# A change to a kernel

A Trainium2 kernel in raw Bass. Each change is traced through the code before it is run; then its result is given, and at the end why.

## The inputs

The reference program's inputs, by name, type and shape:

~~~text
x: float32 [4, 1024, 256]
ctx_2048: float32 [4, 77, 512]
mask_BxS2_ik0: int32 [4, 77]
L0_attn_Wq: float32 [256, 256]
L0_attn_bq: float32 [256]
L0_attn_Wk: float32 [256, 256]
L0_attn_bk: float32 [256]
L0_attn_Wv: float32 [256, 256]
L0_attn_bv: float32 [256]
L0_attn_Wo: float32 [256, 256]
L0_attn_bo: float32 [256]
L0_attn_ln_g: float32 [256]
L0_attn_ln_b: float32 [256]
L0_xattn_b: float32 [1]
L0_ffn_router_w: float32 [256, 8]
L0_ffn_up_w: float32 [8, 256, 1024]
L0_ffn_down_w: float32 [8, 1024, 256]
~~~

## The kernel

This version passes the check below. Parts that the changes do not touch are left out, as marked.

~~~python
from contextlib import ExitStack
import concourse.bass as bass
from concourse import mybir
F32 = mybir.dt.float32
F16 = mybir.dt.float16
BF16 = mybir.dt.bfloat16
I32 = mybir.dt.int32
# ... lines 8 to 14 stand in the diff
TB = N // P
NT = B * TB
LH, LD = 16, 16
HPC = P // LD
XH, XD = 8, 32
XPC = P // XD
KEYS = 77
CTX = 2 * C
EXP, TOPK, HID = 8, 4, 1024
HC = HID // P
SLOTS = 256
SB = SLOTS // P
# ... lines 27 to 30 left out
ROWS = B * N + TRASH
FLAT = XH * KEYS
FCH = -(-FLAT // P)
ROW = 2 * C + 2 * EXP
# ... lines 35 to 43 stand in the diff
TRANS_BATCH = 7 * TB
SMALL_SETUP = CC
SMALL_BATCH = CC + 2 + CC + 4 * TB
SPAN = [(c * P // KEYS, -(-min((c + 1) * P, FLAT) // KEYS)) for c in range(FCH)]
SPAN_MAX = max(b - a for a, b in SPAN)
SEGMENTS = [(c, max(c * P, h * KEYS) - c * P, h, max(c * P, h * KEYS) - h * KEYS,
             min((c + 1) * P, (h + 1) * KEYS) - max(c * P, h * KEYS))
            for c in range(FCH) for h in range(*SPAN[c])]
# ... lines 52 to 60 left out
def layer_kernel(nc, x, ctx, mask, Wq, bq, Wk, bk, Wv, bv, Wo, bo, ln_g, ln_b, xb, router, up, down, out):
    rows = nc.dram_tensor("token_rows", [ROWS, ROW // 2], F32, kind="Internal").ap()
    acc = nc.dram_tensor("token_sums", [ROWS, C], F32, kind="Internal").ap()
    with ExitStack() as all_:
        def keep(name, shape, dt):
            return all_.enter_context(nc.sbuf_tensor(name, shape, dt))
        k = {
            "wu": keep("w_up", [P, EXP, 2, CC, HID], F16),
            "wd": keep("w_down", [P, EXP, 2, HC, C], F16),
# ... lines 70 to 88 left out
def attention(nc, k, rows, acc, x, ctx, mask, Wq, bq, Wk, bk, Wv, bv, Wo, bo, ln_g, ln_b, xb, router, up, down):
    st = ExitStack()
    with st:
        def sb(name, shape, dt=F32):
            return st.enter_context(nc.sbuf_tensor(name, shape, dt))
        def ps(name, shape, dt=F32):
            return st.enter_context(nc.psum_tensor(name, shape, dt))
        def sem(name):
            return st.enter_context(nc.semaphore(name))
# ... lines 98 to 104 left out
        W8 = sb("W8", [P, 2048])
# ... lines 106 to 115 left out
        vx = sb("vx", [P, FCH, SPAN_MAX, XD + 1])
# ... lines 117 to 121 left out
        pT = sb("pT", [P, 2, FCH, P])
# ... lines 123 to 140 left out
        le = sb("le", [P, TB, EXP])
        both = pr[:, :, :, :].rearrange("p r h k -> p (r h k)")[:, 0:2 * TB * EXP * EXP].rearrange(
            "p (r t e j) -> p r t e j", r=2, t=TB, e=EXP)
        cmpa, cmpb = both[:, 0], both[:, 1]
# ... lines 145 to 151 stand in the diff
        wsc = sb("wsc", [P, 1])
        trans = [ps(f"trans{i}", [P, 4, P]) for i in range(2)]
        small = [ps(f"small{i}", [P, 512]) for i in range(2)]
        big = [ps(f"big{i}", [P, 1024]) for i in range(2)]
# ... lines 156 to 158 left out
        setup_loaded, setup_loaded2 = sem("setup_loaded"), sem("setup_loaded2")
        consts, zeros_ready = sem("consts"), sem("zeros_ready")
        x_loaded, ctx_loaded, mask_loaded, w_loaded = sem("x_loaded"), sem("ctx_loaded"), sem("mask_loaded"), sem("w_loaded")
        rows_stored, acc_stored = sem("rows_stored"), sem("acc_stored")
        trans_ready, trans_copied = sem("trans_ready"), sem("trans_copied")
        small_ready, small_free = sem("small_ready"), sem("small_free")
        lnbb_ready, woT_ready = sem("lnbb_ready"), sem("woT_ready")
        vx_loaded, mask_ready, pool_step = sem("vx_loaded"), sem("mask_ready"), sem("pool_step")
        qkv_ready, qk_ready, v_ready = sem("qkv_ready"), sem("qk_ready"), sem("v_ready")
        qm_ready, qs_ready, qe_ready, kmx_ready = sem("qm_ready"), sem("qs_ready"), sem("qe_ready"), sem("kmx_ready")
        km2_ready, kdiag_ready, ks_ready, ke_ready = sem("km2_ready"), sem("kdiag_ready"), sem("ks_ready"), sem("ke_ready")
        rst_ready = sem("rst_ready")
        rden_ready, o_ready = sem("rden_ready"), sem("o_ready")
        xc_ready = sem("xc_ready")
        stat_ready, mv_ready, ve_ready, rstd_ready = sem("stat_ready"), sem("mv_ready"), sem("ve_ready"), sem("rstd_ready")
        z_ready, x1_ready = sem("z_ready"), sem("x1_ready")
        lg_ready, xm_ready, xmb_ready, s_ready, p_ready = sem("lg_ready"), sem("xm_ready"), sem("xmb_ready"), sem("s_ready"), sem("p_ready")
# ... lines 176 to 183 stand in the diff
        acc_out = acc[0:B * N, :].rearrange("(b t p) c -> b p t c", p=P, t=TB)
        up_in = up.rearrange("e (c p) h -> e p c h", p=P)
        down_in = down.rearrange("e (c p) d -> e p c d", p=P)
        def lone(eng):
            eng.sem_inc(passed[eng], 1)
        def one(ap, b):
            a = ap[bass.ds(b, 1)]
# ... lines 191 to 195 left out
        def _(sp):
            for w, mat in enumerate((Wq, Wk, Wv, Wo)):
                sp.dma_start(w_nat[:, w, :, :], mat.rearrange("(o p) c -> p o c", p=P)).then_inc(setup_loaded, 16)
            for w, vec in enumerate((bq, bk, bv)):
                sp.dma_start(bias[:, w * C:(w + 1) * C], vec.partition_broadcast(P)).then_inc(setup_loaded2, 16)
            sp.dma_start(cvec[:, :], bo.partition_broadcast(P)).then_inc(setup_loaded2, 16)
            sp.dma_start(bcol[:, :], xb.partition_broadcast(P)).then_inc(setup_loaded2, 16)
            sp.dma_start(gb[:, 0, :], ln_g.rearrange("(c p) -> p c", p=P), allow_slow_non_contiguous=True).then_inc(setup_loaded2, 16)
            sp.dma_start(gb[:, 1, :], ln_b.rearrange("(c p) -> p c", p=P), allow_slow_non_contiguous=True).then_inc(setup_loaded2, 16)
            sp.dma_start(rw[:, :, :], router.rearrange("(c p) e -> p c e", p=P)).then_inc(setup_loaded2, 16)
            sp.dma_start(ctx_sb[:, :], ctx[0, :, 0:C]).then_inc(ctx_loaded, 16)
            sp.dma_start(mint[:, :], mask[0:1, :]).then_inc(mask_loaded, 16)
            sp.dma_start(W8[:, :].rearrange("p (c h) -> p c h", c=CC), up_in[0]).then_inc(w_loaded, 16)
            def load_values(of_batch):
                for c, p, h, key, n in SEGMENTS:
                    sp.dma_start(vx[p:p + n, c, h - SPAN[c][0], 0:XD], of_batch[key:key + n, C + h * XD:C + (h + 1) * XD]).then_inc(vx_loaded, 16)
            sp.wait_ge(consts, CONST_STEPS)
            load_values(ctx[0])
            sp.wait_ge(zeros_ready, 2)
            for j in range(SB):
                sp.dma_start(rows[B * N + j * P:B * N + (j + 1) * P, :], zero16).then_inc(rows_stored, 16)
                sp.dma_start(acc[B * N + j * P:B * N + (j + 1) * P, :], zero32).then_inc(acc_stored, 16)
# ... lines 218 to 224 stand in the diff
            def store(b):
                sp.wait_ge(x2_ready, TB * b + TB)
                sp.dma_start(acc_out[b] if isinstance(b, int) else one(acc_out, b), Q[:, :, :]).then_inc(acc_stored, 16)
                sp.wait_ge(hi_ready, TB * b + TB)
                sp.wait_ge(lo_ready, TB * b + TB)
                sp.wait_ge(gates_ready, b + 1)
# ... lines 231 to 243 stand in the diff
                next_piece(B - 1, q)
            store(B - 1)
            sp.wait_ge(acc_stored, 16 * (SB + B))
            sp.wait_ge(rows_stored, 16 * (SB + B))
        @block.gpsimd
        def _(pool):
            steps = [0]
            def done(ins):
                steps[0] += 1
                ins.then_inc(consts, 1)
                pool.wait_ge(consts, steps[0])
            done(pool.memset(ident[:, :], 0.0))
            done(pool.affine_select(out=ident[:, :], in_=ident[:, :], compare_op=ALU.not_equal, fill=1.0,
                                    base=0, pattern=[[-1, P]], channel_multiplier=1))
            done(pool.memset(ones[:, :], 1.0))
# ... lines 259 to 264 stand in the diff
            for c, (h0, h1) in enumerate(SPAN):
                col = vx[:, c, 0:h1 - h0, XD]
                done(pool.memset(col, 1.0))
                done(pool.affine_select(out=col, in_=col, compare_op=ALU.is_ge, fill=0.0, base=c * P - h0 * KEYS,
# ... lines 269 to 276 left out
                                        base=d - 1, pattern=[[d, heads]], channel_multiplier=-1))
            for c in range(CC):
                done(pool.tensor_copy(state[:, c, P:P + HPC], bsel[:, :]))
            done(pool.memset(lower[:, :, :], 1.0))
# ... lines 281 to 290 stand in the diff
                lone(pool)
                pool.tensor_scalar(ve[:, kind, i:i + 1], mv[:, kind, i, 1:2], LN_EPS, None, ALU.add).then_inc(ve_ready, 1)
                pool.wait_ge(ve_ready, n)
                pool.tensor_tensor(rstd[:, kind, i:i + 1], ve[:, kind, i:i + 1], nhalf[:, 0:1], ALU.pow).then_inc(rstd_ready, 1)
            with pool.Fori(0, B) as b:
                pool.wait_ge(mask_loaded, 16 * b + 16)
                lone(pool)
                pool.tensor_scalar(mrow[:, :], mint[:, :], -1.0, 1.0, ALU.mult, ALU.add).then_inc(pool_step, 1)
                pool.wait_ge(pool_step, 1 + b)
                lone(pool)
                for h in range(XPC):
                    ins = pool.tensor_scalar(mbf[:, h, :], mrow[:, :], MASKED, None, ALU.mult)
                ins.then_inc(mask_ready, 1)
                for i in range(TB):
                    if i == 0:
# ... lines 306 to 319 stand in the diff
                        pool.tensor_tensor(Q[:, i, :].rearrange("p (c d) -> p c d", c=CC), Q[:, i, :].rearrange("p (c d) -> p c d", c=CC),
# ... lines 321 to 326 stand in the diff
                for o in range(CC):
                    use = w * CC + o
                    act.wait_ge(trans_ready, use + 1)
                    dst = wqkv[:, :, w * C + o * P:w * C + (o + 1) * P] if w < 3 else woT[:, :, o * P:(o + 1) * P]
                    act.activation(dst, trans[use % 2][:, 0:CC, :], ACT.Copy).then_inc(trans_copied, 1)
            def copy_stage(b, stage, i, scale=1.0):
                s = trans_use(stage, i)
                act.wait_ge(trans_ready, TRANS_SETUP + TRANS_BATCH * b + s + 1)
                act.activation(tT[:, i % 2, :, :], trans[s % 2][:, 0:CC, :], ACT.Copy, scale=scale).then_inc(trans_copied, 1)
            def copy_probs(b, part, j):
                s = 3 * TB + CROSS[part, j]
# ... lines 338 to 349 stand in the diff
                        copy_stage(b, 0, i)
# ... lines 351 to 357 stand in the diff
                        act.wait_ge(ks_ready, b + 1)
# ... lines 359 to 375 stand in the diff
                        copy_probs(b, "pb", i - 3)
                    if 2 <= i < TB + 2:
                        act.wait_ge(s_ready, TB * b + i - 1)
                        act.activation(pr[:, (i - 2) % 2, :, :], pr[:, (i - 2) % 2, :, :], ACT.Exp).then_inc(p_ready, 1)
                for i in range(TB):
                    copy_stage(b, 4, i)
                    act.activation(XR[:, i, 0:C], Q[:, i, :], ACT.Copy, scale=XSCALE).then_inc(hi_ready, 1)
# ... lines 383 to 385 left out
        def _(dve):
# ... lines 387 to 390 left out
            dve.wait_ge(consts, CONST_STEPS)
            for c in range(CC):
                dve.tensor_scalar(kdiag[:, c, :], ones[:, :], gb[:, 1, c:c + 1], None, ALU.mult).then_inc(lnbb_ready, 1)
            for c in range(CC):
                dve.wait_ge(small_ready, c + 1)
# ... lines 396 to 409 stand in the diff
                dve.tensor_copy(at, wcl[:, :])
# ... lines 411 to 422 stand in the diff
                dve.wait_ge(stat_ready, n + 1)
                lone(dve)
                dve.bn_aggr(mv[:, kind, i, :], stat[:, i % 2, :]).then_inc(mv_ready, 1)
            def norm(b, kind, i, tile, ready):
                dve.wait_ge(rstd_ready, 3 * TB * b + TB * kind + i + 1)
                dve.tensor_scalar(tile, tile, mv[:, kind, i, 0:1], rstd[:, kind, i:i + 1], ALU.subtract, ALU.mult).then_inc(ready, 1)
            with dve.Fori(0, B) as b:
                for c in range(CC):
                    kt = small_wait(b, c)
                    dve.tensor_tensor(kbd[:, c, :, :], kt[:, 0:KEYS].unsqueeze(1).to_broadcast([P, XPC, KEYS]),
                                      hsel[:, :].unsqueeze(2).to_broadcast([P, XPC, KEYS]), ALU.mult).then_inc(small_free, 1)
                dve.wait_ge(rows_stored, 16 * (SB + b))
# ... lines 435 to 444 stand in the diff
                    dve.tensor_tensor(K[:, i, :], src[:, C:2 * C], bias[:, C:2 * C], ALU.add).then_inc(qk_ready, 1)
                    dve.tensor_tensor(V[:, i, :, 0:P], src[:, 2 * C:3 * C].rearrange("p (c d) -> p c d", c=CC),
                                      bias[:, 2 * C:3 * C].rearrange("p (c d) -> p c d", c=CC), ALU.add).then_inc(v_ready, 1)
                    q3 = Q[:, i, :].rearrange("p (h d) -> p h d", h=LH)
                    dve.wait_ge(qk_ready, 2 * n + 2)
                    dve.tensor_reduce(qm[:, i % 2, :], q3, AX_X, ALU.max).then_inc(qm_ready, 1)
                    if i == 0:
                        dve.tensor_copy(kmx[:, :], K[:, 0, :]).then_inc(kmx_ready, 1)
                    else:
                        dve.wait_ge(kmx_ready, n)
# ... lines 455 to 462 stand in the diff
                for c in range(CC):
                    dve.tensor_scalar(kdiag[:, c, :], ident[:, :], km2[:, c:c + 1], None, ALU.mult).then_inc(kdiag_ready, 1)
                kb = small_wait(b, CC + 1)
                for g in range(2):
# ... lines 467 to 473 stand in the diff
                    dve.wait_ge(rst_ready, CC * b + c + 1)
                    dve.scalar_tensor_tensor(out=state[:, c, 0:P].rearrange("p (h d) -> p h d", h=HPC),
                                             in0=sp_[:, 0:P].rearrange("p (h d) -> p h d", h=HPC), scalar=rst[:, c:c + 1],
                                             in1=bsel[:, :].unsqueeze(2).to_broadcast([P, HPC, LD]),
                                             op0=ALU.mult, op1=ALU.mult).then_inc(small_free, 1)
                for i in range(TB + 1):
                    if i < TB:
# ... lines 481 to 486 left out
                        dve.tensor_tensor(K[:, i, :].rearrange("p (c h d) -> p c h d", c=CC, h=HPC),
                                          o[:, :, 0:P].rearrange("p c (h d) -> p c h d", h=HPC),
                                          rd.unsqueeze(3).to_broadcast([P, CC, HPC, LD]), ALU.mult).then_inc(small_free, 1)
                        dve.wait_ge(small_free, SMALL_SETUP + SMALL_BATCH * b + s + 1)
# ... lines 491 to 503 stand in the diff
                        dve.wait_ge(xc_ready, n + 1)
                        dve.tensor_tensor(V[:, i, :, 0:P], y[:, 0:C].rearrange("p (c d) -> p c d", c=CC),
                                          X[:, i, :].rearrange("p (c d) -> p c d", c=CC), ALU.add).then_inc(small_free, 1)
                        dve.wait_ge(small_free, SMALL_SETUP + SMALL_BATCH * b + 2 * CC + 2 + TB + i + 1)
                        stats_src = V[:, i, :, 0:P]
                        dve.bn_stats(stat[:, i % 2, :], stats_src).then_inc(stat_ready, 1)
                        dve.wait_ge(stat_ready, 3 * TB * b + TB + i + 1)
                        lone(dve)
                        dve.bn_aggr(mv[:, 1, i, :], stat[:, i % 2, :]).then_inc(mv_ready, 1)
# ... lines 513 to 524 stand in the diff
                        dve.wait_ge(lg_ready, n + 1)
                        dve.tensor_reduce(xm[:, i % 2, :], lg, AX_X, ALU.max).then_inc(xm_ready, 1)
                        dve.wait_ge(xm_ready, n + 1)
                        dve.tensor_scalar(xmb[:, i % 2, :], xm[:, i % 2, :], bcol[:, 0:1], None, ALU.add).then_inc(xmb_ready, 1)
                        dve.wait_ge(xmb_ready, n + 1)
                        dve.scalar_tensor_tensor(out=pr[:, i % 2, :, :], in0=lg, scalar=bcol[:, 0:1],
                                                 in1=xmb[:, i % 2, :].unsqueeze(2).to_broadcast([P, XH, KEYS]),
                                                 op0=ALU.add, op1=ALU.subtract).then_inc(s_ready, 1)
                    j = i - 3
                    if j >= 0:
# ... lines 535 to 539 left out
                        dve.tensor_tensor(Q[:, j, :].rearrange("p (h d) -> p h d", h=XH), o[:, :, 0:XD],
                                          xr8[:, j % 2, :].unsqueeze(2).to_broadcast([P, XH, XD]), ALU.mult).then_inc(small_free, 1)
# ... lines 542 to 550 left out
                for i in range(TB):
                    n = TB * b + i
                    dve.wait_ge(hi_ready, n + 1)
                    dve.scalar_tensor_tensor(out=XR[:, i, C:2 * C], in0=Q[:, i, :], scalar=XSCALE, in1=XR[:, i, 0:C],
                                             op0=ALU.mult, op1=ALU.subtract).then_inc(lo_ready, 1)
# ... lines 556 to 562 left out
                dve.tensor_reduce(lm[:, :], L[:, :, :], AX_X, ALU.max).then_inc(route_step, 1)
# ... lines 564 to 566 left out
                dve.tensor_tensor(le[:, :, :], L[:, :, :], lm[:, :].unsqueeze(2).to_broadcast([P, TB, EXP]), ALU.subtract).then_inc(le_shift, 1)
                dve.wait_ge(route_step, r0 + 3)
                dve.tensor_tensor(cmpb[:, :, :, :], cmpb[:, :, :, :], lower[:, :, :].unsqueeze(1).to_broadcast([P, TB, EXP, EXP]), ALU.mult).then_inc(route_step, 1)
                dve.wait_ge(route_step, r0 + 4)
                dve.tensor_tensor(cmpa[:, :, :, :], cmpa[:, :, :, :], cmpb[:, :, :, :], ALU.add).then_inc(route_step, 1)
                dve.wait_ge(route_step, r0 + 5)
                dve.tensor_reduce(rk[:, :, :], cmpa[:, :, :, :], AX_X, ALU.add).then_inc(route_step, 1)
                dve.wait_ge(route_step, r0 + 6)
                dve.tensor_copy(k["rank"][:, :, bass.ds(TB * b, TB)].rearrange("p e t -> p t e"), rk[:, :, :])
                dve.wait_ge(le_ready, b + 1)
                dve.scalar_tensor_tensor(out=le[:, :, :], in0=rk[:, :, :], scalar=float(TOPK), in1=le[:, :, :],
                                         op0=ALU.is_lt, op1=ALU.mult).then_inc(route_step, 1)
                dve.wait_ge(route_step, r0 + 7)
                dve.tensor_reduce(gsum[:, 0, :], le[:, :, :], AX_X, ALU.add).then_inc(route_step, 1)
# ... lines 581 to 583 left out
                dve.tensor_tensor(XR[:, :, 2 * C:ROW].bitcast(F32), le[:, :, :],
                                  gsum[:, 1, :].unsqueeze(2).to_broadcast([P, TB, EXP]), ALU.mult).then_inc(gates_ready, 1)
        @block.tensor
        def _(pe):
            pe.wait_ge(consts, CONST_STEPS)
# ... lines 589 to 604 left out
            with pe.Fori(0, B) as b:
# ... lines 606 to 643 left out
                for c in range(CC):
                    dst = small_slot(CC + 2 + c)
                    for i in range(TB):
                        if c == 0 and i % 4 == 0:
                            pe.wait_ge(ke_ready, 2 * b + i // 4 + 1)
                        ins = pe.matmul(dst[:, 0:P + 1], K[:, i, c * P:(c + 1) * P], V[:, i, c, :], start=(i == 0), stop=(i == TB - 1))
                    ins.then_inc(small_ready, 1)
                for i in range(TB + 1):
# ... lines 652 to 654 left out
                    if i >= 1:
# ... lines 656 to 659 left out
                        dst = small_slot(2 * CC + 2 + j)
                        for c in range(CC):
                            ins = pe.matmul(dst[:, c * (P + HPC):(c + 1) * (P + HPC)], qT[:, c, :], state[:, c, :], start=True, stop=True)
                        ins.then_inc(small_ready, 1)
                for i in range(TB + 1):
# ... lines 665 to 667 left out
                    if i >= 1:
# ... lines 669 to 672 left out
                        dst = small_slot(2 * CC + 2 + TB + j)
                        for c in range(CC):
                            ins = pe.matmul(dst[:, 0:C], zT[:, c, :], woT[:, c, :], start=(c == 0), stop=(c == CC - 1))
# ... lines 676 to 679 left out
                for i in range(TB + 4):
# ... lines 681 to 684 left out
                    if 0 <= j < TB:
                        pe.wait_ge(p_ready, TB * b + j + 1)
                        flat = pr[:, j % 2, :, :].rearrange("p h k -> p (h k)")
                        for part, chunks in (("pa", range(4)), ("pb", range(4, FCH))):
                            s = 3 * TB + CROSS[part, j]
# ... lines 690 to 695 left out
                    if 0 <= j < TB:
# ... lines 697 to 699 left out
                        for c in range(CC):
                            dst = big[j % 2][:, LOGIT0 + c * XPC * KEYS:LOGIT0 + (c + 1) * XPC * KEYS]
                            pe.matmul(dst, x1T[:, c, :], kbd[:, c, :, :].rearrange("p h k -> p (h k)"), start=True, stop=False)
                            ins = pe.matmul(dst, one16[:, :], mbf[:, :, :].rearrange("p h k -> p (h k)"), start=False, stop=True)
                        ins.then_inc(lg_ready, 1)
                    j = i - 4
                    if 0 <= j < TB:
                        pe.wait_ge(trans_copied, TRANS_SETUP + TRANS_BATCH * b + 3 * TB + CROSS["pb", j] + 1)
                        dst = small_slot(2 * CC + 2 + 2 * TB + j)
                        for c, (h0, h1) in enumerate(SPAN):
                            n = min(P, FLAT - c * P)
                            ins = pe.matmul(dst[:, h0 * (XD + 1):h1 * (XD + 1)], pT[0:n, j % 2, c, :],
                                            vx[0:n, c, 0:h1 - h0, :].rearrange("p h d -> p (h d)"),
                                            start=(c == 0), stop=(c == FCH - 1), skip_group_check=True)
                        ins.then_inc(small_ready, 1)
                for i in range(TB + 1):
# ... lines 716 to 718 left out
                    if i >= 1:
                        j = i - 1
                        x2T = copied(4, j)
                        dst = small_slot(2 * CC + 2 + 3 * TB + j)
                        for c in range(CC):
                            ins = pe.matmul(dst[:, 0:EXP], x2T[:, c, :], rw[:, c, :], start=(c == 0), stop=(c == CC - 1))
                        ins.then_inc(small_ready, 1)
def routing(nc, k):
    st = ExitStack()
    with st:
        def sb(name, shape, dt=F32):
            return st.enter_context(nc.sbuf_tensor(name, shape, dt))
        def sem(name):
            return st.enter_context(nc.semaphore(name))
        PER = N * B // SLOTS
        HALF = NT // 2
        rank, ones, ident = k["rank"], k["ones"], k["ident"]
        chosen = sb("chosen", [P, EXP, NT])
        before = sb("before", [P, P])
# ... lines 738 to 771 left out
        fac = sb("fac", [P, 3, EXP])
# ... lines 773 to 775 left out
        made, dve_step, chosen_ready, counts_ready = sem("made"), sem("dve_step"), sem("chosen_ready"), sem("counts_ready")
        hot_ready, table_step = sem("hot_ready"), sem("table_step")
# ... lines 778 to 782 left out
            def done(ins):
                n[0] += 1
                ins.then_inc(made, 1)
                pool.wait_ge(made, n[0])
# ... lines 787 to 802 left out
        def _(dve):
            n = [0]
            def done(ins):
                n[0] += 1
                ins.then_inc(dve_step, 1)
                dve.wait_ge(dve_step, n[0])
# ... lines 809 to 812 left out
            done(dve.tensor_scalar(steps256[:, :], iof[:, 0:PER], float(SLOTS), None, ALU.mult))
# ... lines 814 to 817 left out
            done(dve.tensor_tensor_scan(flat(incl), flat(reset), total, 0.0, ALU.mult, ALU.add))
            done(dve.tensor_tensor(cmpt[:, :, :], incl[:, :, NT - 1:NT].to_broadcast([P, EXP, PER]),
                                   steps256[:, :].unsqueeze(1).to_broadcast([P, EXP, PER]), ALU.is_gt))
            done(dve.tensor_reduce(tiles[:, :], cmpt[:, :, :], AX_X, ALU.add))
            done(dve.tensor_tensor_scan(endt[:, :], ones[:, 0:EXP], tiles[:, :], 0.0, ALU.mult, ALU.add))
            done(dve.tensor_tensor(start[:, :], endt[:, :], tiles[:, :], ALU.subtract))
            done(dve.tensor_tensor(flat(pos), flat(incl), total, ALU.subtract))
            done(dve.tensor_tensor(flat(pos), flat(pos), prefix, ALU.add))
            done(dve.tensor_scalar(start[:, :], start[:, :], float(SLOTS), None, ALU.mult))
            done(dve.tensor_tensor(pos[:, :, :], pos[:, :, :], start[:, :].unsqueeze(2).to_broadcast([P, EXP, NT]), ALU.add))
            for j in range(TOPK):
                done(dve.scalar_tensor_tensor(out=picked[:, :, :].rearrange("p t e -> p e t"), in0=rank[:, :, :], scalar=float(j),
                                              in1=pos[:, :, :], op0=ALU.is_equal, op1=ALU.mult))
                done(dve.tensor_reduce(posk[:, j, :], picked[:, :, :], AX_X, ALU.add))
# ... lines 832 to 837 left out
            for h in range(2):
                for j in range(TOPK):
                    for t in range(HALF):
# ... lines 841 to 844 left out
                        dve.tensor_scalar(hi_hot[:, q % RING, :], io16[:, :], hif[:, j, T:T + 1], val[:, t:t + 1],
                                          ALU.is_equal, ALU.mult).then_inc(hot_ready, 1)
# ... lines 847 to 849 left out
            done(dve.tensor_reduce(te[:, :], cmpe[:, :, :], AX_X, ALU.add))
            done(dve.tensor_scalar(te[:, :], te[:, :], float(EXP - 1), None, ALU.min))
            done(dve.tensor_copy(k["tile_expert"][:, :], te[:, :]))
            done(dve.tensor_tensor(hot[:, :, :], te[:, :].unsqueeze(2).to_broadcast([P, ETILES, EXP]),
                                   eiof[:, :].unsqueeze(1).to_broadcast([P, ETILES, EXP]), ALU.is_equal))
            done(dve.reciprocal(inv[:, :], k["wpow"][:, :]))
# ... lines 856 to 863 stand in the diff
                done(dve.tensor_reduce(dst[:, :], tmp[:, :, :], AX_X, ALU.add))
            done(dve.tensor_tensor(k["pick"][:, :, :], hot[:, :, :], fac[:, 2, :].unsqueeze(1).to_broadcast([P, ETILES, EXP]), ALU.mult))
            dve.wait_ge(table_step, TOPK * NT)
            done(dve.tensor_scalar(late[:, :], table[1][:, 0:EBLOCKS], 0.0, float(HALF * P), ALU.is_gt, ALU.mult))
            done(dve.tensor_tensor(late[:, :], table[1][:, 0:EBLOCKS], late[:, :], ALU.add))
            done(dve.tensor_tensor(token[:, :], table[0][:, 0:EBLOCKS], late[:, :], ALU.add))
            done(dve.scalar_tensor_tensor(out=empty[:, :], in0=token[:, :], scalar=0.0, in1=pad[:, :], op0=ALU.is_equal, op1=ALU.mult))
            done(dve.scalar_tensor_tensor(out=k["slot_row"][:, :], in0=token[:, :], scalar=-1.0, in1=empty[:, :], op0=ALU.add, op1=ALU.add))
        @block.tensor
        def _(pe):
# ... lines 874 to 878 left out
            for q in range(TOPK * NT):
                half, at = divmod(q, TOPK * HALF)
                pe.wait_ge(hot_ready, 2 * q + 2)
                pe.matmul(table[half][:, 0:EBLOCKS], lo_hot[:, q % RING, :], hi_hot[:, q % RING, :],
                          start=(at == 0), stop=(at == TOPK * HALF - 1)).then_inc(table_step, 1)
def experts(nc, k, rows, acc):
    st = ExitStack()
    with st:
        def sb(name, shape, dt=F32):
            return st.enter_context(nc.sbuf_tensor(name, shape, dt))
        def ps(name, shape, dt=F32):
            return st.enter_context(nc.psum_tensor(name, shape, dt))
        def sem(name):
            return st.enter_context(nc.semaphore(name))
# ... lines 893 to 906 left out
        xg_loaded = [sem(f"xg_loaded{i}") for i in range(2)]
        y_added = [sem(f"y_added{i}") for i in range(2)]
        xt_ready, xt_copied, up_ready, gelu_ready = sem("xt_ready"), sem("xt_copied"), sem("up_ready"), sem("gelu_ready")
        hh_ready, hl_ready, down_ready, y_ready = sem("hh_ready"), sem("hl_ready"), sem("down_ready"), sem("y_ready")
        gather_rows_ready, add_rows_ready = sem("gather_rows_ready"), sem("add_rows_ready")
        gp_ready, gate_ready, table_loaded = sem("gp_ready"), sem("gate_ready"), sem("warm_ready")
        passed = {e: sem(f"tiles_passed_{i}") for i, e in enumerate((nc.gpsimd, nc.scalar))}
        block = st.enter_context(nc.Block())
        def lone(eng):
            eng.sem_inc(passed[eng], 1)
        @block.gpsimd
        def _(pool):
            def slot_rows(dst, t, ready):
                at = t * SB
                src = k["slot_row"][:, bass.ds(at, SB)] if not isinstance(at, int) else k["slot_row"][:, at:at + SB]
                lone(pool)
                pool.tensor_copy(dst, src).then_inc(ready, 1)
                pool.wait_ge(ready, t + 1)
                lone(pool)
            def gather(t, par, half):
                slot_rows(gather_rows[:, par, :], t, gather_rows_ready)
                for j in range(SB):
                    pool.indirect_dma_start(xg[:, par, j, :], None, rows,
                                            bass.IndirectOffsetOnAxis(ap=gather_rows[:, par, j:j + 1], axis=0)
                                            ).then_inc(xg_loaded[par], 16)
            def add(t, par, half):
                for j in range(SB):
                    pool.indirect_dma_start(acc, bass.IndirectOffsetOnAxis(ap=add_rows[:, par, j:j + 1], axis=0),
                                            y[:, par, j, :], None, compute_op=ALU.add).then_inc(y_added[par], 16)
# ... lines 936 to 940 left out
            def result(t, par, half, prior):
# ... lines 942 to 945 left out
                lone(pool)
                add(t, par, half)
# ... lines 948 to 963 left out
        def _(pe):
# ... lines 965 to 972 left out
            def up_products(t, par, half, e, prior=True):
                pe.wait_ge(xt_copied, t + 1)
                w = k["wu"][:, bass.ds(e, 1), :, :, :].rearrange("p e s c h -> p (e s) c h")
# ... lines 976 to 987 left out
            def down_products(t, par, half, e, prior=True):
                pe.wait_ge(hl_ready, PAIRS * (t + 1))
                w = k["wd"][:, bass.ds(e, 1), :, :, :].rearrange("p e s c d -> p (e s) c d")
# ... lines 991 to 1000 left out
            def expert_of(t):
                at = k["tile_expert"][0:1, bass.ds(t, 1)] if not isinstance(t, int) else k["tile_expert"][0:1, t:t + 1]
                return pe.value_load(at, min_val=0, max_val=EXP - 1)
# ... lines 1004 to 1022 left out
        def _(act):
            act.activation(warm[:, :], k["nhalf"][:, 0:1], ACT.Gelu_apprx_tanh).then_inc(table_loaded, 1)
            def gelus(t, par, half, prior=True):
                sc = k["up_scale"][:, bass.ds(t, 1)] if not isinstance(t, int) else k["up_scale"][:, t:t + 1]
                for p in range(PAIRS):
# ... lines 1028 to 1030 left out
                    lone(act)
                    act.activation(h[:, p, :], psu[p][:, :], ACT.Gelu_apprx_tanh, scale=sc).then_inc(gelu_ready, 1)
            def results(t, par, half, prior=True):
# ... lines 1034 to 1037 left out
                lone(act)
                for j in range(SB):
                    g = t * SB + j
                    scale = gate[:, bass.ds(g, 1)] if not isinstance(g, int) else gate[:, g:g + 1]
                    act.activation(y[:, par, j, :], psy[par][:, j, :], ACT.Copy, scale=scale).then_inc(y_ready, 1)
# ... lines 1043 to 1058 left out
        def _(dve):
            def take_rows(t, par, half, prior=True):
# ... lines 1061 to 1064 left out
                pick = k["pick"][:, bass.ds(t, 1), :] if not isinstance(t, int) else k["pick"][:, t:t + 1, :]
                dve.tensor_tensor(gp[:, par, :, :], xg[:, par, :, C:ROW // 2], pick.to_broadcast([P, SB, EXP]),
                                  ALU.mult).then_inc(gp_ready, 1)
                dve.wait_ge(gp_ready, t + 1)
                at = t * SB
                dst = gate[:, bass.ds(at, SB)] if not isinstance(at, int) else gate[:, at:at + SB]
                dve.tensor_reduce(dst, gp[:, par, :, :], AX_X, ALU.add).then_inc(gate_ready, 1)
            def halves(t, par, half, prior=True):
                sc = k["h_scale"][:, bass.ds(t, 1)] if not isinstance(t, int) else k["h_scale"][:, t:t + 1]
                if prior:
                    dve.wait_ge(down_ready, SB * (t - 1))
                for p in range(PAIRS):
# ... lines 1077 to 1079 left out
                    dve.tensor_scalar(hi, h[:, p, :], sc, None, ALU.mult).then_inc(hh_ready, 1)
                    dve.wait_ge(hh_ready, PAIRS * t + (p + 1))
                    dve.scalar_tensor_tensor(out=lo, in0=h[:, p, :], scalar=sc, in1=hi, op0=ALU.mult, op1=ALU.subtract).then_inc(hl_ready, 1)
# ... lines 1083 to 1095 left out
def last_norm(nc, k, acc, out):
    st = ExitStack()
    with st:
        def sem(name):
            return st.enter_context(nc.semaphore(name))
# ... lines 1101 to 1107 left out
        loaded = [sem(f"loaded{g}") for g in range(GROUPS)]
        stats_ready, mv_ready, var_ready, rstd_ready, normed, stored = (
            sem("fstats_ready"), sem("fmv_ready"), sem("fvar_ready"), sem("frstd_ready"), sem("normed"), sem("stored"))
# ... lines 1111 to 1114 left out
        def _(sp):
            for g in range(GROUPS):
                sp.dma_start(s[:, g * G:(g + 1) * G, :], a[:, g * G:(g + 1) * G, :]).then_inc(loaded[g], 16)
            for g in range(GROUPS):
                sp.wait_ge(normed, (g + 1) * G)
                sp.dma_start(o[g], s[:, g * G:(g + 1) * G, :]).then_inc(stored, 16)
            sp.wait_ge(stored, 16 * GROUPS)
        @block.vector
        def _(dve):
            for t in range(NT + 3):
# ... lines 1125 to 1130 left out
                if t >= 3:
                    i = t - 3
                    dve.wait_ge(rstd_ready, i + 1)
                    dve.tensor_scalar(s[:, i, :], s[:, i, :], mv[:, i, 0:1], rstd[:, i:i + 1], ALU.subtract, ALU.mult).then_inc(normed, 1)
        @block.gpsimd
        def _(pool):
            for t in range(NT):
                pool.wait_ge(mv_ready, t + 1)
                pool.tensor_scalar(var[:, t:t + 1], mv[:, t, 1:2], LN_EPS, None, ALU.add).then_inc(var_ready, 1)
                pool.wait_ge(var_ready, t + 1)
                pool.tensor_tensor(rstd[:, t:t + 1], var[:, t:t + 1], k["nhalf"][:, 0:1], ALU.pow).then_inc(rstd_ready, 1)
# ... lines 1142 to 1145 left out
def kernel(**inputs):
# ... lines 1147 to 1152 left out
    for name in _INS:
        a = _np.ascontiguousarray(inputs[name])
        arrays[f"in_{name}_dram"] = a
        args.append(nc.dram_tensor(f"in_{name}_dram", a.shape, _mybir.dt.from_np(a.dtype), kind="ExternalInput").ap())
    for i, (shape, dtype) in enumerate(_OUTS):
        dt = _mybir.dt.from_np(_np.dtype(dtype))
        args.append(nc.dram_tensor(f"out_{i}_dram", shape, dt, kind="ExternalOutput").ap())
# ... lines 1160 to 1162 left out
~~~

## The check

Each version is built for the chip and then run in the instruction-level simulator with its race detector on. The run must end, and the outputs must be finite and agree with the reference within bounds. A version can fail by a data race, a semaphore race, a deadlock, NaN or inf, wrong values, a read of memory that it has not written, or a refusal by the build. The simulator fills memory that was never written with NaN and refuses most reads of bytes that still belong to an earlier tile. The race detector takes semaphore waits and drains, with what follows from them, as order. Queue order serves between TensorE's matmuls and transposes, except in the row-tile case below; on another engine it does not order a compute instruction's write after an earlier compute instruction's read, whatever the distance. It also counts as data races, when nothing orders them, two engines on one PSUM bank and 32-partition quadrant, reads included; two matmuls from different row tiles of one tiling mode into one bank and quadrant; and two Pool instructions in which different Q7 cores both read or both write the same 16 partitions, the cores being counted from each operand's start partition. A wait on an engine's compute instruction covers its earlier compute instructions. Most reads of SBUF or PSUM bytes last written under another tensor's name are refused, padding included.

## Change 1, to the kernel above

~~~diff
--- before.py
+++ after.py
@@ -8,7 +8,7 @@
 ALU = mybir.AluOpType
 ACT = mybir.ActivationFunctionType
 AX_X = mybir.AxisListType.X
-ABSMAX = bass.bass_isa.ReduceOp.absmax
+SUM = bass.bass_isa.ReduceOp.add
 P = 128
 B, N, C = 4, 1024, 256
 CC = C // P
@@ -35,9 +35,11 @@
 LN_EPS = 1e-5
 MASKED = -1e30
 XSCALE = 64.0
-WTARGET = 64.0
+WTARGET = 2.0 ** 14
+HTARGET = 2.0 ** 10
+LOWS = 4
 LOGIT0 = 1024 - 512 - XPC * KEYS
-CONST_STEPS = 17 + 3 * FCH
+CONST_STEPS = 18 + 3 * FCH
 PIECES = 4
 EXPONENT = 0x7F800000
 TRANS_SETUP = 4 * CC
@@ -145,7 +147,9 @@
         lower = sb("lower", [P, EXP, EXP])
         rk = sb("rk", [P, TB, EXP])
         gsum = sb("gsum", [P, 2, TB])
-        wmx = sb("wmx", [P, 1])
+        wsq = sb("wsq", [P, 1])
+        wnorm = sb("wnorm", [P, 1])
+        phalf = sb("phalf", [P, 1])
         wall = sb("wall", [P, 1])
         wcl = sb("wcl", [P, 1])
         wrp = sb("wrp", [P, 1])
@@ -176,8 +180,8 @@
         xr8_ready, r2_ready, x2_ready = sem("xr8_ready"), sem("r2_ready"), sem("x2_ready")
         hi_ready, lo_ready = sem("hi_ready"), sem("lo_ready")
         L_ready, route_step, le_shift, le_ready, gates_ready = sem("L_ready"), sem("route_step"), sem("le_shift"), sem("le_ready"), sem("gates_ready")
-        wmx_ready, wall_ready, wstep, wsc_ready, whi_ready, w_split = (
-            sem("wmx_ready"), sem("wall_ready"), sem("wstep"), sem("wsc_ready"), sem("whi_ready"), sem("w_split"))
+        wsq_ready, wall_ready, wnorm_ready, wstep, wsc_ready, whi_ready, w_split = (
+            sem("wsq_ready"), sem("wall_ready"), sem("wnorm_ready"), sem("wstep"), sem("wsc_ready"), sem("whi_ready"), sem("w_split"))
         passed = {e: sem(f"passed_{i}") for i, e in enumerate((nc.gpsimd, nc.scalar, nc.vector))}
         x_in = x.rearrange("b (t p) c -> b p t c", p=P)
         rows_out = rows[0:B * N, :].rearrange("(b t p) r -> b p t r", p=P, t=TB)
@@ -218,7 +222,7 @@
             sp.wait_ge(trans_ready, TRANS_SETUP)
             sp.dma_start(X[:, :, :], x_in[0]).then_inc(x_loaded, 16)
             def next_piece(b, q):
-                sp.wait_ge(w_split, PIECES * b + (q + 1))
+                sp.wait_ge(w_split, LOWS * (PIECES * b + (q + 1)))
                 e, src = 2 * b + (q + 1) // 2, (up_in, down_in)[(q + 1) % 2]
                 piece = one(src, e) if not isinstance(e, int) else src[e]
                 sp.dma_start(W8[:, :].rearrange("p (c h) -> p c h", c=piece.shape[1]), piece).then_inc(w_loaded, 16)
@@ -231,13 +235,15 @@
                 sp.dma_start(rows_out[b] if isinstance(b, int) else one(rows_out, b),
                              KZ[:, :].rearrange("p (t r) -> p t r", t=TB)).then_inc(rows_stored, 16)
             with sp.Fori(0, B - 1) as b:
-                for q in range(PIECES):
+                for q in range(2):
                     next_piece(b, q)
                 sp.wait_ge(small_free, SMALL_SETUP + SMALL_BATCH * b + 2 * CC + 2 + 2 * TB)
                 sp.dma_start(X[:, :, :], one(x_in, b + 1)).then_inc(x_loaded, 16)
                 sp.dma_start(ctx_sb[:, :], one(ctx, b + 1)[:, 0:C]).then_inc(ctx_loaded, 16)
                 sp.wait_ge(mask_ready, b + 1)
                 sp.dma_start(mint[:, :], mask[bass.ds(b + 1, 1), :]).then_inc(mask_loaded, 16)
+                next_piece(b, 2)
+                next_piece(b, 3)
                 store(b)
                 load_values(one(ctx, b + 1))
             for q in range(PIECES - 1):
@@ -259,6 +265,7 @@
             pool.memset(zero16, 0.0).then_inc(zeros_ready, 1)
             pool.memset(zero32, 0.0).then_inc(zeros_ready, 1)
             done(pool.memset(nhalf[:, :], -0.5))
+            done(pool.memset(phalf[:, :], 0.5))
             done(pool.memset(one16[:, :], 1.0))
             done(pool.memset(V[:, :, :, P:P + 1], 1.0))
             done(pool.memset(vx[:, :, :, :], 0.0))
@@ -281,10 +288,21 @@
             done(pool.affine_select(out=lower[:, :, :], in_=lower[:, :, :], compare_op=ALU.is_gt, fill=0.0,
                                     base=0, pattern=[[1, EXP], [-1, EXP]], channel_multiplier=0))
             assert steps[0] == CONST_STEPS
-            def all_max(b, q):
-                pool.wait_ge(wmx_ready, PIECES * b + (q + 1))
+            def piece_norm(b, q):
+                pool.wait_ge(wsq_ready, PIECES * b + (q + 1))
                 lone(pool)
-                pool.partition_all_reduce(wall[:, :], wmx[:, :], P, ABSMAX).then_inc(wall_ready, 1)
+                pool.partition_all_reduce(wall[:, :], wsq[:, :], P, SUM).then_inc(wall_ready, 1)
+                pool.wait_ge(wall_ready, PIECES * b + (q + 1))
+                pool.tensor_tensor(wnorm[:, :], wall[:, :], phalf[:, :], ALU.pow).then_inc(wnorm_ready, 1)
+            def split_low(b, q, part):
+                wt = (k["wu"], k["wd"])[q % 2]
+                at = wt[:, bass.ds(2 * b + q // 2, 1), :, :, :].rearrange("p e s c h -> p s (e c h)")
+                n = 2048 // LOWS
+                if part == 0:
+                    pool.wait_ge(whi_ready, PIECES * b + q + 1)
+                lone(pool)
+                pool.tensor_tensor(at[:, 1, part * n:(part + 1) * n], W8[:, part * n:(part + 1) * n],
+                                   at[:, 0, part * n:(part + 1) * n], ALU.subtract).then_inc(w_split, 1)
             def inverse_deviation(b, kind, i):
                 n = 3 * TB * b + TB * kind + i + 1
                 pool.wait_ge(mv_ready, n)
@@ -306,14 +324,19 @@
                         pool.wait_ge(small_free, SMALL_SETUP)
                     pool.wait_ge(trans_ready, TRANS_SETUP + TRANS_BATCH * b + i + 1)
                     pool.tensor_tensor(X[:, i, :], X[:, i, :], cvec[:, :], ALU.add).then_inc(xc_ready, 1)
-                    if i in (0, 6):
-                        all_max(b, i // 6)
+                    if i == 2:
+                        piece_norm(b, 0)
+                    if i >= TB - LOWS:
+                        split_low(b, 0, i - (TB - LOWS))
                 for kind in (0, 1):
+                    if kind == 0:
+                        piece_norm(b, 1)
                     for i in range(TB):
-                        if kind == 1 and i == 0:
-                            all_max(b, 2)
                         inverse_deviation(b, kind, i)
-                all_max(b, 3)
+                        if kind == 0 and i >= TB - LOWS:
+                            split_low(b, 1, i - (TB - LOWS))
+                        if kind == 1 and i == 2:
+                            piece_norm(b, 2)
                 for i in range(TB + 1):
                     if i < TB:
                         pool.wait_ge(small_free, SMALL_SETUP + SMALL_BATCH * b + 2 * CC + 2 + 2 * TB + i + 1)
@@ -321,6 +344,12 @@
                                            V[:, i, :, 0:P], ALU.add).then_inc(r2_ready, 1)
                     if i >= 1:
                         inverse_deviation(b, 2, i - 1)
+                    if i < LOWS:
+                        split_low(b, 2, i)
+                    if i == LOWS + 1:
+                        piece_norm(b, 3)
+                for part in range(LOWS):
+                    split_low(b, 3, part)
         @block.scalar
         def _(act):
             for w in range(4):
@@ -338,12 +367,18 @@
                 act.wait_ge(trans_ready, TRANS_SETUP + TRANS_BATCH * b + s + 1)
                 rows_, at, n = (P, 0, 4) if part == "pa" else (FLAT - 4 * P, 4, 1)
                 act.activation(pT[0:rows_, j % 2, at:at + n, :], trans[s % 2][0:rows_, 0:n, :], ACT.Copy).then_inc(trans_copied, 1)
+            def high_place(b, q):
+                wt = (k["wu"], k["wd"])[q % 2]
+                return wt[:, bass.ds(2 * b + q // 2, 1), 0, :, :].rearrange("p e c h -> p (e c h)")
+            def square_sum(b, q):
+                act.wait_ge(w_loaded, 16 * (PIECES * b + q + 1))
+                lone(act)
+                act.activation(high_place(b, q).bitcast(BF16), W8[:, :], ACT.Square, accum_out=wsq[:, 0:1]).then_inc(wsq_ready, 1)
             def split_high(b, q):
                 act.wait_ge(wsc_ready, PIECES * b + (q + 1))
-                wt = (k["wu"], k["wd"])[q % 2]
-                dst = wt[:, bass.ds(2 * b + q // 2, 1), 0, :, :].rearrange("p e c h -> p (e c h)")
                 lone(act)
-                act.activation(dst, W8[:, :], ACT.Copy, scale=wsc[:, 0:1]).then_inc(whi_ready, 1)
+                act.activation(high_place(b, q), W8[:, :], ACT.Copy, scale=wsc[:, 0:1])
+                act.activation(W8[:, :], W8[:, :], ACT.Copy, scale=wsc[:, 0:1]).then_inc(whi_ready, 1)
             with act.Fori(0, B) as b:
                 for i in range(TB + 2):
                     if i < TB:
@@ -351,7 +386,9 @@
                     if i >= 2:
                         act.wait_ge(qs_ready, TB * b + i - 1)
                         act.activation(Q[:, i - 2, :], Q[:, i - 2, :], ACT.Exp).then_inc(qe_ready, 1)
-                    if i == 3:
+                    if i == 1:
+                        square_sum(b, 0)
+                    if i == 5:
                         split_high(b, 0)
                 for g in range(2):
                     if g == 0:
@@ -359,17 +396,23 @@
                     else:
                         act.wait_ge(small_free, SMALL_SETUP + SMALL_BATCH * b + CC + 2)
                     act.activation(K[:, g * 4:g * 4 + 4, :], K[:, g * 4:g * 4 + 4, :], ACT.Exp).then_inc(ke_ready, 1)
-                split_high(b, 1)
+                square_sum(b, 1)
                 for i in range(TB):
                     copy_stage(b, 1, i)
+                    if i == 4:
+                        split_high(b, 1)
                 for i in range(TB):
                     copy_stage(b, 2, i)
-                    if i == 4:
+                    if i == 2:
+                        square_sum(b, 2)
+                    if i == TB - 1:
                         split_high(b, 2)
                 for i in range(TB + 4):
                     if i < TB:
                         copy_stage(b, 3, i, XD ** -0.5)
-                    if i == 5:
+                    if i == 6:
+                        square_sum(b, 3)
+                    if i == 10:
                         split_high(b, 3)
                     if 0 <= i - 3 < TB:
                         copy_probs(b, "pa", i - 3)
@@ -396,14 +439,11 @@
                 dve.tensor_tensor(cvec[:, c * P:(c + 1) * P], small[c][:, 0:P], cvec[:, c * P:(c + 1) * P], ALU.add).then_inc(small_free, 1)
             for c in range(CC):
                 dve.tensor_scalar(woT[:, c, :], woT[:, c, :], gb[:, 0, c:c + 1], None, ALU.mult).then_inc(woT_ready, 1)
-            def abs_max(b, q):
-                dve.wait_ge(w_loaded, 16 * (PIECES * b + q + 1))
-                dve.tensor_reduce(wmx[:, :], W8[:, :], AX_X, ALU.max, apply_absolute_value=True).then_inc(wmx_ready, 1)
             def scale(b, q):
                 n = PIECES * b + q
                 at = k["wpow"][:, bass.ds(n, 1)]
-                dve.wait_ge(wall_ready, n + 1)
-                dve.tensor_scalar(wcl[:, :], wall[:, :], 1e-30, None, ALU.max).then_inc(wstep, 1)
+                dve.wait_ge(wnorm_ready, n + 1)
+                dve.tensor_scalar(wcl[:, :], wnorm[:, :], 1e-18, None, ALU.max).then_inc(wstep, 1)
                 dve.wait_ge(wstep, 3 * n + 1)
                 dve.tensor_scalar(wcl[:, :].bitcast(I32), wcl[:, :].bitcast(I32), EXPONENT, None, ALU.bitwise_and).then_inc(wstep, 1)
                 dve.wait_ge(wstep, 3 * n + 2)
@@ -411,12 +451,6 @@
                 dve.reciprocal(wrp[:, :], wcl[:, :]).then_inc(wstep, 1)
                 dve.wait_ge(wstep, 3 * n + 3)
                 dve.tensor_scalar(wsc[:, :], wrp[:, :], WTARGET, None, ALU.mult).then_inc(wsc_ready, 1)
-            def split_low(b, q):
-                wt = (k["wu"], k["wd"])[q % 2]
-                at = wt[:, bass.ds(2 * b + q // 2, 1), :, :, :].rearrange("p e s c h -> p s (e c h)")
-                dve.wait_ge(whi_ready, PIECES * b + q + 1)
-                dve.scalar_tensor_tensor(out=at[:, 1, :], in0=W8[:, :], scalar=wsc[:, 0:1], in1=at[:, 0, :],
-                                         op0=ALU.mult, op1=ALU.subtract).then_inc(w_split, 1)
             def stats(b, kind, i, src):
                 n = 3 * TB * b + TB * kind + i
                 dve.bn_stats(stat[:, i % 2, :], src).then_inc(stat_ready, 1)
@@ -435,10 +469,6 @@
                 dve.wait_ge(acc_stored, 16 * (SB + b))
                 for i in range(TB):
                     n = TB * b + i
-                    if i in (0, 6):
-                        abs_max(b, i // 6)
-                    if i == 3:
-                        split_low(b, 0)
                     src = big[i % 2]
                     dve.wait_ge(qkv_ready, n + 1)
                     dve.tensor_tensor(Q[:, i, :], src[:, 0:C], bias[:, 0:C], ALU.add).then_inc(qk_ready, 1)
@@ -455,8 +485,8 @@
                         dve.tensor_tensor(kmx[:, :], kmx[:, :], K[:, i, :], ALU.max).then_inc(kmx_ready, 1)
                     dve.wait_ge(qm_ready, n + 1)
                     dve.tensor_tensor(q3, q3, qm[:, i % 2, :].unsqueeze(2).to_broadcast([P, LH, LD]), ALU.subtract).then_inc(qs_ready, 1)
-                    if i in (1, 7):
-                        scale(b, i // 6)
+                    if i == 3:
+                        scale(b, 0)
                 km = small_wait(b, CC)
                 dve.tensor_reduce(km2[:, :], km[:, 0:C].rearrange("p (c t) -> p c t", c=CC), AX_X, ALU.max).then_inc(small_free, 1)
                 dve.wait_ge(small_free, SMALL_SETUP + SMALL_BATCH * b + CC + 1)
@@ -467,7 +497,6 @@
                     dve.tensor_tensor(K[:, 4 * g:4 * g + 4, :], K[:, 4 * g:4 * g + 4, :],
                                       kb[:, 0:C].unsqueeze(1).to_broadcast([P, 4, C]), ALU.subtract
                                       ).then_inc((ks_ready, small_free)[g], 1)
-                split_low(b, 1)
                 for c in range(CC):
                     sp_ = small_wait(b, CC + 2 + c)
                     dve.reciprocal(rst[:, c:c + 1], sp_[:, P:P + 1]).then_inc(rst_ready, 1)
@@ -491,13 +520,11 @@
                         stats(b, 0, i, K[:, i, :])
                     if i >= 1:
                         norm(b, 0, i - 1, K[:, i - 1, :], z_ready)
+                    if i == 2:
+                        scale(b, 1)
                 for i in range(TB + 1):
-                    if i == 0:
-                        abs_max(b, 2)
-                    if i == 2:
+                    if i == 6:
                         scale(b, 2)
-                    if i == 5:
-                        split_low(b, 2)
                     if i < TB:
                         n = TB * b + i
                         y = small_wait(b, 2 * CC + 2 + TB + i)
@@ -513,12 +540,8 @@
                     if i >= 1:
                         norm(b, 1, i - 1, V[:, i - 1, :, 0:P], x1_ready)
                 for i in range(TB + 3):
-                    if i == 1:
-                        abs_max(b, 3)
-                    if i == 3:
+                    if i == TB + 1:
                         scale(b, 3)
-                    if i == 6:
-                        split_low(b, 3)
                     if i < TB:
                         n = TB * b + i
                         lg = big[i % 2][:, LOGIT0:LOGIT0 + XH * KEYS].rearrange("p (h k) -> p h k", h=XH)
@@ -856,8 +879,8 @@
             wp = k["wpow"][:, :].rearrange("p (e m) -> p e m", m=2)
             iv = inv[:, :].rearrange("p (e m) -> p e m", m=2)
             done(dve.tensor_scalar(fac[:, 0, :], wp[:, :, 0], 1.0 / (XSCALE * WTARGET), None, ALU.mult))
-            done(dve.tensor_scalar(fac[:, 1, :], iv[:, :, 0], WTARGET, None, ALU.mult))
-            done(dve.scalar_tensor_tensor(out=fac[:, 2, :], in0=wp[:, :, 0], scalar=1.0 / (WTARGET * WTARGET),
+            done(dve.tensor_scalar(fac[:, 1, :], iv[:, :, 0], HTARGET, None, ALU.mult))
+            done(dve.scalar_tensor_tensor(out=fac[:, 2, :], in0=wp[:, :, 0], scalar=1.0 / (HTARGET * WTARGET),
                                           in1=wp[:, :, 1], op0=ALU.mult, op1=ALU.mult))
             for f, dst in ((0, k["up_scale"]), (1, k["h_scale"])):
                 done(dve.tensor_tensor(tmp[:, :, :], hot[:, :, :], fac[:, f, :].unsqueeze(1).to_broadcast([P, ETILES, EXP]), ALU.mult))
~~~

### Trace

1. Hunks in order.
- Constants: `ABSMAX` becomes `SUM`, `WTARGET` 2^14, new `HTARGET` 2^10 and `LOWS` 4, `CONST_STEPS` plus one.
- Tensors: `wmx` gives way to `wsq`, `wnorm`, `phalf`, each [P, 1]. Semaphores: `wsq_ready`, `wnorm_ready`.
- SP: `next_piece` waits for `LOWS` times the former `w_split`; the calls `next_piece(b, 2)` and `next_piece(b, 3)` move after the X, ctx and mask loads.
- Pool: memset of `phalf`; `piece_norm`; `split_low` in four parts, reading `W8` and the high place.
- Scalar: `square_sum` writes the high place as bf16 and `wsq`; `split_high` gains a second activation that writes `W8` in place. Calls move.
- Vector: `abs_max` and `split_low` removed, `scale` waits on `wnorm_ready`, calls move.
- Routing: `fac` uses `HTARGET`.

2. Constants. One more `done(...)` is added for `phalf`, and `CONST_STEPS` goes from 17 to 18 plus 3·FCH. The assertion stays balanced. `phalf` is written by Pool and waited for inside `done`, so Pool's `pow` reads written bytes.

3. Scaling. Is fp16 range exceeded? `wnorm` is the root of the sum of squares of the whole piece, so |w| ≤ norm. The exponent mask leaves a power of two above norm/2, so |w·wsc| < 2·2^14 = 32768, below the fp16 maximum. The high factor carries WTARGET, undone by `1.0 / (XSCALE * WTARGET)`; `fac[2]` divides by HTARGET·WTARGET. With `fac[1]` = HTARGET·inv, the hidden scale and down scale cancel. The arithmetic agrees.

4. `square_sum`. The output is `high_place(b, q).bitcast(BF16)`, 2048 two-byte elements over 2048 fp16 elements, legal in SBUF. `wsq` is reused per piece. Piece 1's write follows `w_loaded` 32, which follows `w_split` 4. Those Pool subtractions follow `whi_ready` and, in Pool's waits, `wall_ready` 1. The read of `wsq` is therefore before the next write. The bf16 junk is overwritten in `split_high` after `wsc_ready`, which descends from `wsq_ready`. That write pair is ordered.

5. `split_high`, the first call (b=0, i=5). The instructions are
`act.activation(high_place(b, q), W8[:, :], ACT.Copy, scale=wsc[:, 0:1])`
and then `act.activation(W8[:, :], W8[:, :], ACT.Copy, scale=wsc[:, 0:1]).then_inc(whi_ready, 1)`.
The first reads all 2048 columns of `W8`; the second writes the same columns. Is there a wait between them? The first carries no `then_inc`, and nothing stands between the two. `lone(act)` stands before the first and only increments a semaphore nobody waits on in the printed lines. The Trainium skill's PSUM page calls the ScalarE queue strict FIFO, but its VectorE page warns that an engine's queue is not by itself a visibility fence, and the check states that queue order on an engine other than TensorE does not order a write after an earlier read. The earlier wait `wsc_ready` covers neither instruction. The read and the overwrite of `W8` are thus unordered for the detector. This recurs for every piece, on every schedule.

6. Other `W8` accesses. `square_sum` reads `W8` too, but the in-place write follows `wsc_ready` n+1, descended from `wsq_ready`. That pair closes. Pool's four low parts read `W8` after part 0's `whi_ready`, and a wait on a compute instruction covers the engine's earlier compute ones, so high place and `W8` are both settled. SP reloads `W8` at `w_split` 4, 8, 12, after all four parts.

7. `wsc`. Vector rewrites it after `wnorm_ready` n+1, which needs the next `w_loaded`, which needs `w_split` of the previous piece and so its `whi_ready`. Both activations are done by then.

8. Progress for pieces 0 and 1, b=0. Pool issues `piece_norm(b, 0)` at i=2; Scalar's `square_sum` at i=1 needs only `w_loaded` 16 and copy stages 0 and 1. Vector's `scale(b, 0)` at i=3 precedes Scalar's `split_high` at i=5. Pool's low parts run at i=4 to 7. No loop of waits appears there. Piece 1's `square_sum` needs `w_loaded` 32, reached after Pool's i=7, before the kind-0 `piece_norm`.

9. Progress for piece 3, b=0. Scalar at i=6 of the cross loop runs `square_sum(b, 3)` ahead of `copy_probs(b, "pa", 3)`. It waits for `w_loaded` 64, so for `next_piece(0, 2)`, so for `w_split` 12, so for Pool's `split_low(b, 2, 3)`. That stands in Pool's i=3 trip, after the wait for `small_free` SMALL_SETUP + 2·CC+2+2·TB+4. The fourth such slot is the value product j=3, whose matmul waits for `trans_copied` of `CROSS["pb", 3]`.

10. Can that copy come earlier? Scalar copies probabilities j = i−3, so before i=6 only j=0, 1, 2 are copied, and j=3 stands behind the `square_sum`. Scalar waits for SP, SP for Pool, Pool for Vector, Vector for TensorE, TensorE for Scalar. `CROSS` itself is left out, yet the copy of j=3 is printed after the blocking call. This is a cycle in the first batch, met after piece 0's `split_high`.

11. Ranking. The unordered read and overwrite of `W8` happens at Scalar's i=5 in the first Q loop, certain on every schedule. The cycle of waits is equally certain but lies in the later cross loop, so the run passes through the `W8` overwrite first. The forecast is a data race on `W8` between the two activations; a hang would be reported instead only if the detector missed that pair.

Verdict before the run: it fails with a data race (chance of passing: 3 in 100).

### Result

The version deadlocked.

~~~text
DeadlockException: Deadlock detected!
simulate(): machine quiescent with 13 timeline(s) still parked — deadlock:
  Core 0: PE waits for ACT, ACT waits for SP, SP waits for PL, PL waits for DVE, DVE waits for PE.
  The program has branches, so an instruction said to be still to come may never run.
  Core 0: PE is stuck at I-2512 (Matmult, kernel.py:633): trans_copied (Sem111) is 45 and must be >= 46. ACT I-812 (Activation, kernel.py:364) adds 1 on each pass of its loop, and ACT is stuck in that loop at I-1067; 55 more instructions would add to it.
  Core 0: ACT is stuck at I-1067 (EventSemaphore, just before kernel.py:376): w_loaded (Sem107) is 48 and must be >= 64. SP I-105 (DMACopy, kernel.py:228) adds 16 on each pass of its loop, and SP is stuck in that loop at I-146; 6 more instructions would add to it.
  Core 0: SP
~~~

## Trying a fix

Steps 9 and 10 name this cycle: `w_loaded` at 48 of 64 holds ACT in `square_sum(b, 3)`, and `trans_copied` at 45 of 46 holds PE. With Pool's order left as it is, the call must follow `copy_probs` for j=3. The patch also orders step 5's overwrite of `W8`, which this message does not report.

~~~diff
--- before.py
+++ after.py
@@ -300,5 +300,5 @@
                 n = 2048 // LOWS
                 if part == 0:
-                    pool.wait_ge(whi_ready, PIECES * b + q + 1)
+                    pool.wait_ge(whi_ready, 2 * (PIECES * b + q + 1))
                 lone(pool)
                 pool.tensor_tensor(at[:, 1, part * n:(part + 1) * n], W8[:, part * n:(part + 1) * n],
@@ -378,5 +378,6 @@
                 act.wait_ge(wsc_ready, PIECES * b + (q + 1))
                 lone(act)
-                act.activation(high_place(b, q), W8[:, :], ACT.Copy, scale=wsc[:, 0:1])
+                act.activation(high_place(b, q), W8[:, :], ACT.Copy, scale=wsc[:, 0:1]).then_inc(whi_ready, 1)
+                act.wait_ge(whi_ready, 2 * (PIECES * b + q) + 1)
                 act.activation(W8[:, :], W8[:, :], ACT.Copy, scale=wsc[:, 0:1]).then_inc(whi_ready, 1)
             with act.Fori(0, B) as b:
@@ -411,5 +412,5 @@
                     if i < TB:
                         copy_stage(b, 3, i, XD ** -0.5)
-                    if i == 6:
+                    if i == 8:
                         square_sum(b, 3)
                     if i == 10:
~~~

At i=8 the copies for j=3 and j=4 are issued, so Pool can finish piece 2 and SP can load piece 3. `split_high(b, 3)` at i=10 needs Vector's `scale` at i=9 and Pool's i=5, whose value product needs only copies through i=8. `whi_ready` now counts two per piece, and Pool's wait is doubled to match. The risk is a left-out wait, or a race that the deadlock hid in a later phase. Chance of passing: 84 in 100.

The patched version passed the check.

The pass confirms that the call at `i == 8` breaks the cycle; the forecast's count of copies through i=8 rested in part on left-out TensorE lines. The two `whi_ready` hunks add order that the reported deadlock did not need, and no run tested them alone. The patch gives up two trips of lead for `square_sum(b, 3)` and the unwaited pair of activations. The patched version was not run on a chip.

## Why change 1 failed

The rule that decides comes from the code: each engine issues in order, so a wait that nothing can satisfy also holds the later instructions that its own producer needs. Before the change the Vector engine took the low half of piece 2 in a loop ahead of the value products, so the next load depended on none of them. The hang page of the Trainium skill names unsatisfiable semaphore waits as a hang cause, so a chip would hang too (not run).

The trace in hindsight. Steps 9 and 10 traced the real cycle. PE is reported at an unprinted line, waiting for count 46. After the 45 copies issued before the call, the next is the "pa" copy of j=3, just ahead of the "pb" copy that step 9 names; ACT issues both behind the same `square_sum(b, 3)`. Step 5 put a race ahead of it, on `act.activation(W8[:, :], W8[:, :], ACT.Copy, scale=wsc[:, 0:1])` after the instruction that reads `W8`. The failing run went through that pair for pieces 0, 1 and 2 and reported no race, so step 11's forecast of a data race report in place of the hang is false. Why no race was reported is not shown: the check's stated rule reads otherwise, and no printed line of the failing version orders the two. The patched version puts a wait between them, so its pass does not settle the question.

Step 5 also stretched the VectorE page. Its measured hazard is a read after a write, on VectorE and for a ScalarE accumulator output used as the next `scale`, not a write after a read on ScalarE, whose queue the skill calls strict FIFO.

Step 11 ranked by position in the program. The cycle in steps 9 and 10 needed no reading of the detector's rule, only waits and issue order, and was the firmer finding.

To carry over. When buffer-freeing work moves to another engine's queue, follow each reload wait through to the instruction that frees the buffer, and check that nothing ahead of it in its queue needs work queued behind the waiting instruction. Beside a race that rests on a reading of the detector's rule, give a cycle counted out from printed waits a share of the forecast too.
